# A change to a kernel

A Trainium2 kernel in raw Bass. Each change is traced through the code before it is run; then its result is given, and at the end why.

## The inputs

The reference program's inputs, by name, type and shape:

~~~text
L0_attn_inp: float32 [8, 512, 128]
L0_attn_W_logA: float32 [16, 1, 8]
L0_attn_b_logA: float32 [16, 1]
L0_attn_W_XBC: float32 [16, 136, 8]
L0_attn_b_XBC: float32 [16, 136]
L0_attn_W_gate: float32 [16, 8, 8]
L0_attn_b_gate: float32 [16, 8]
L0_attn_W_out: float32 [128, 128]
L0_attn_b_out: float32 [128]
L0_ffn_wqkv: float32 [2, 128, 1536]
L0_ffn_q_scale: float32 [2, 64]
L0_ffn_k_scale: float32 [2, 64]
L0_ffn_wo: float32 [2, 512, 128]
L0_ffn_ln_g: float32 [2, 128]
L0_ffn_ln_b: float32 [2, 128]
L0_ffn_w1: float32 [2, 128, 682]
L0_ffn_b1: float32 [2, 682]
L0_ffn_w2: float32 [2, 341, 128]
L0_ffn_b2: float32 [2, 128]
~~~

## The kernel

This version passes the check below. Parts that the changes do not touch are left out, as marked.

~~~python
from contextlib import ExitStack
import concourse.bass as bass
from concourse import mybir
F32 = mybir.dt.float32
BF16 = mybir.dt.bfloat16
F32R = mybir.dt.float32r
ALU = mybir.AluOpType
ACT = mybir.ActivationFunctionType
AX = mybir.AxisListType
NB, T, D = 8, 512, 128
P = 128
NT = T // P
MH, CH, NS = 16, D // 16, 64
PAIRS = MH // 2
HQ = 4
XW = 160
PARTS = 80
EPS = 1e-5
HEADS, DH, WIN, DEPTH = 8, 64, 64, 2
HID = D * 4 * 2 // 3
F_QKV, F_O, F_1 = 0, 1536, 2048
F_2 = F_1 + 2 * HID
F_N = F_2 + 3 * P
FADE_N = (NT - 2) * D
OUT_AT, TURN_AT, TURN1_AT, LOG_A_AT = 2, 7, 8, 10
GATE_AT = 6
C_ID, C_CAUSAL, C_MASK, C_MASK0, C_CENTRE, C_NAT, C_OWN, C_HEADS = 0, 128, 256, 384, 512, 640, 768, 1024
C_SCAN = C_HEADS + 2 * MH
C_TAB = C_SCAN + T
C_SEL = C_TAB + 4 * NT * 64
C_N = C_SEL + MH * P
W_B, W_C, W_G, W_LA = 0, 1024, 2048, 2176
W_SPLIT = W_LA + MH
W_X, W_O, W_BB, W_BC, W_BG, W_BLA = (W_SPLIT + n for n in (0, 128, 256, 264, 272, 273))
W_N = W_BLA + 1
def mixer_phase(nc, x, wm, rows, consts, X1, XT, cst, loads, loaded):
    with ExitStack() as ctx:
        def sb(name, shape, dt=F32):
            return ctx.enter_context(nc.sbuf_tensor(name, shape, dt))
        def sem(name):
            return ctx.enter_context(nc.semaphore(name))
        w_rest = sb("m_w_rest", [P, W_N - W_SPLIT])
        w_parts = [sb(f"m_w_part{i}", [P, W_SPLIT], F32R) for i in range(2)]
        bias_x = sb("m_bias_x", [P, D])
        bias_o = sb("m_bias_o", [P, D])
        ident_b = sb("m_ident_b", [P, P], BF16)
        causal_b = sb("m_causal_b", [P, NT, P], BF16)
        nat_b = sb("m_nat_b", [P, P], BF16)
        sel_b = sb("m_sel_b", [P, MH, P], BF16)
        nsel_b = sb("m_nsel_b", [P, MH, P], BF16)
        heads_b = sb("m_heads_b", [P, 2 * MH], BF16)
        half_neg = sb("m_half_neg", [P, NT])
        sums = [sb(f"m_sums{n}", [P, NT]) for n in range(2)]
        mean = [sb(f"m_mean{n}", [P, NT]) for n in range(2)]
        centred = [sb(f"m_centred{n}", [P, NT, D]) for n in range(2)]
        csq = [sb(f"m_csq{n}", [P, NT, D]) for n in range(2)]
# ... lines 57 to 71 left out
        BT = sb("m_BT", [P, PAIRS, T])
        sel_f = BT[:, :, :].rearrange("p a t -> p (a t)")[:, 0:MH * P]
        CT = sb("m_CT", [P, PAIRS, T])
        w_whole = CT[:, :, :].rearrange("p a t -> p (a t)")[:, 0:W_SPLIT]
        decay = sb("m_decay", [P, 4, T])
        AG = sb("m_AG", [P, 4, T])
# ... lines 78 to 86 left out
        psP = [ctx.enter_context(nc.psum_tensor(f"m_ring{i}", [P, 512], F32)) for i in range(2)]
        psD = [ctx.enter_context(nc.psum_tensor(f"m_diff{i}", [P, 512], F32)) for i in range(2)]
        psG = [ctx.enter_context(nc.psum_tensor(f"m_G{i}", [P, 512], F32)) for i in range(2)]
        psY = ctx.enter_context(nc.psum_tensor("m_Y", [P, 512], F32))
        psI = ctx.enter_context(nc.psum_tensor("m_I", [P, 512], F32))
# ... lines 92 to 104 left out
        def counted(name, n):
            return name, sem("m_" + name), n
        s_x, s_const, s_w, s_sel, s_bias = (sem("m_s_" + n) for n in ("x", "const", "w", "sel", "bias"))
        zeroed, converted, split_done = sem("m_zeroed"), sem("m_converted"), sem("m_split_done")
        norm_names = ("mean", "centred", "csq", "ve", "rstd", "xn")
        norm_done = [{k: counted(f"{k}{n}_done", 2 if k in ("mean", "ve") else 1) for k in norm_names} for n in range(2)]
        xT_full, xnT_done, xnT_rest_done = counted("xT_full", 1), counted("xnT_done", 2), counted("xnT_rest_done", 1)
        la_full, la_done, cum_done = counted("la_full", 1), counted("la_done", 1), counted("cum_done", 1)
        part_done = counted("part_done", 4)
        rest_done = counted("rest_done", 2)
        xb_done, xs_done = counted("xb_done", 1), counted("xs_done", 1)
        bc_done, gate_done = counted("bc_done", 2 * PAIRS), counted("gate_done", 1)
        start_done, fade_done = counted("start_done", 1), counted("fade_done", 1)
        diff_full, decay_done = counted("diff_full", MH), counted("decay_done", MH)
        g_full, ag_done, y_full = counted("g_full", MH), counted("ag_done", MH), counted("y_full", MH)
        bt_done, xf_done, delta_done = counted("bt_done", 6), counted("xf_done", 1), counted("delta_done", 3)
        state_done, i_full, mix_done = counted("state_done", 4), counted("i_full", 1), counted("mix_done", 4)
        plus_done, o_full, x1_done = counted("plus_done", 1), counted("o_full", 1), counted("x1_done", 1)
        x1T_full, xT2_done = counted("x1T_full", 1), counted("xT2_done", 1)
        def has(eng, c, s, k=None):
            _, semaphore, n = c
            assert k is None or k > -n
            eng.wait_ge(semaphore, (s + 1) * n + (n if k is None else k))
        read_by = {"X": (xb_done, 1), "gate": (gate_done, 1), "start": (start_done, 1), "fade": (fade_done, 1)}
# ... lines 129 to 131 left out
        read_by |= {f"dS{c}": (delta_done, c + 1) for c in range(NT - 1)}
        def ring_wait_free(eng, name, s):
            b, u = place[name]
            before, k = read_by[held[b][u - 1]]
            has(eng, before, s, k if u else k - before[2])
            return ring_banks[b]
        def ring_wait_full(eng, name, s):
            b, u = place[name]
            eng.wait_ge(ring_full[b], (s + 1) * uses[b] + u + 1)
            return ring_banks[b]
        def filled(mm, name):
            mm.then_inc(ring_full[place[name][0]], 1)
        producers = {
            "pe": [xT_full, la_full, diff_full, g_full, y_full, i_full, o_full, x1T_full],
            "act": [norm_done[0]["csq"], xnT_done, la_done, xs_done, bc_done,
                    start_done, fade_done, decay_done, bt_done, xT2_done],
            "dve": [norm_done[n][k] for n in range(2) for k in ("mean", "centred", "ve", "xn")]
                   + [norm_done[1]["csq"], xnT_rest_done, part_done, gate_done, cum_done, rest_done, xb_done, ag_done,
                      xf_done, delta_done, state_done, mix_done, x1_done],
            "pool": [norm_done[0]["rstd"], norm_done[1]["rstd"], plus_done],
        }
        def credit(eng, who):
            for _, semaphore, n in producers[who]:
                eng.sem_inc(semaphore, n)
        def over_sequences(eng, first, body, last):
            first()
            body(0, False, True)
            with eng.Fori(1, NB - 1) as s:
                body(s, True, True)
            body(NB - 1, True, False)
            last()
        block = ctx.enter_context(nc.Block())
        @block.sync
        def _(sp):
            sp.dma_start(X1[:, 0:NT, :], x[0].rearrange("(t p) d -> p t d", p=P)).then_inc(s_x, 16)
            sp.dma_start(cst[:, :], consts[:, 0:C_TAB]).then_inc(s_const, 16)
            sp.dma_start(w_whole, wm[:, 0:W_SPLIT]).then_inc(s_w, 16)
            sp.dma_start(w_rest[:, :], wm[:, W_SPLIT:]).then_inc(s_w, 16)
            sp.dma_start(sel_f, consts[:, C_SEL:C_N]).then_inc(s_sel, 16)
            sp.dma_start(bias_o[:, :], rows[1:2, :].broadcast_to([P, D])).then_inc(s_bias, 16)
            sp.dma_start(bias_x[:, :], rows[0:1, :].broadcast_to([P, D])).then_inc(s_bias, 16)
            for s in range(1, NB):
                sp.wait_ge(s_x, 16 * s)
# ... lines 175 to 179 left out
        def _(pe):
# ... lines 181 to 184 left out
            def product(out, at, n):
                for i, (wp, xp) in enumerate(((0, 0), (0, 1), (1, 0))):
                    mm = pe.matmul(out, w_parts[wp][:, at:at + n], xnT_parts[xp][:, :], start=(i == 0), stop=(i == 2))
                return mm
            def turn_norm(n, s):
                has(pe, norm_done[n]["xn"], s)
                for t in range(NT):
                    mm = pe.transpose(psI[:, t * P:(t + 1) * P], xn[n][:, t, :], ident)
                mm.then_inc((xT_full, x1T_full)[n][1], 1)
            def turn_first(s):
                has(pe, xT2_done, s - 1, 0)
                has(pe, la_done, s - 1)
                turn_norm(0, s)
            def log_a_of(s):
                has(pe, xnT_rest_done, s)
                pe.wait_ge(s_w, 32)
                pe.wait_ge(split_done, 2)
                product(psI[0:MH, :], W_LA, MH).then_inc(la_full[1], 1)
            def project_out(s):
                has(pe, mix_done, s)
                for t in range(NT):
                    mm = pe.matmul(psI[:, t * P:(t + 1) * P], y_gated[:, t * P:(t + 1) * P],
                                   w_rest[:, W_O - W_SPLIT:W_O - W_SPLIT + D], start=True, stop=True)
                mm.then_inc(o_full[1], 1)
            def turn_second(s):
                has(pe, x1_done, s)
                turn_norm(1, s)
            def intra(h, s):
                g, j = h // HQ, h % HQ
                has(pe, ag_done, s, h + 1)
                if h == 0:
                    has(pe, xs_done, s)
                    has(pe, mix_done, s, 0)
                for c in range(NT):
                    mm = pe.matmul(psY[32 * g:32 * g + 32, c * P:(c + 1) * P],
                                   x_spread[:, c * HQ + g, 32 * j:32 * j + 32], AG[:, h % 4, c * P:(c + 1) * P],
                                   start=(j == 0 and c == 0), stop=(j == HQ - 1), skip_group_check=True)
                mm.then_inc(y_full[1], 1)
            def states(i, s, after):
                if 1 <= i < 7:
                    n = i - 1
                    bank = ring_wait_free(pe, f"Bt{n}", s)
                    for q in range(4):
                        p = (n % 2) * 4 + q
                        mm = pe.transpose(bank[:, q * P:(q + 1) * P], BT[:, p, (n // 2) * P:(n // 2 + 1) * P], ident)
                    filled(mm, f"Bt{n}")
                elif 7 <= i < 10:
                    c = i - 7
                    has(pe, xf_done, s)
                    has(pe, bt_done, s, 2 * c + 2)
                    bank = ring_wait_free(pe, f"dS{c}", s)
                    for p in range(PAIRS):
                        g = p // 2
# ... lines 238 to 257 left out
            def first():
                turn_first(0)
                log_a_of(0)
            def body(s, before, after):
                has(pe, xnT_done, s)
                has(pe, xnT_rest_done, s)
                bank = ring_wait_free(pe, "X", s)
                for t in range(NT):
                    mm = pe.matmul(bank[:, t * P:(t + 1) * P], xnT[:, t * P:(t + 1) * P],
# ... lines 267 to 270 left out
                for p in range(PAIRS):
                    for k, off in (("B", W_B), ("C", W_C)):
                        bank = ring_wait_free(pe, f"{k}{p}", s)
                        filled(product(bank[:, :], off + p * P, P), f"{k}{p}")
                    if before and p == OUT_AT:
                        project_out(s - 1)
                    if before and p == TURN_AT:
                        turn_second(s - 1)
                    if p + 1 == GATE_AT:
                        bank = ring_wait_free(pe, "gate", s)
                        filled(product(bank[:, :], W_G, D), "gate")
                if not before:
                    pe.wait_ge(converted, 6)
                def chunk_sums():
                    has(pe, part_done, s)
                    bank = ring_wait_free(pe, "start", s)
                    filled(pe.matmul(bank[:, :], nat_b[0:PARTS, :], cum_parts[0:PARTS, :], start=True, stop=True), "start")
                    bank = ring_wait_free(pe, "fade", s)
                    for c in range(NT - 1):
                        end = cum_parts[0:PARTS, c * P + P - 1:c * P + P].broadcast_to([PARTS, P])
                        if c:
                            pe.matmul(bank[:, (c - 1) * D:c * D], end, nat_b[0:PARTS, :], start=True, stop=True)
                        to = bank[:, FADE_N + c * MH:FADE_N + (c + 1) * MH]
                        pe.matmul(to, end, heads_b[0:PARTS, 0:MH], start=True, stop=False)
                        mm = pe.matmul(to, cum_parts[0:PARTS, c * P:(c + 1) * P], heads_b[0:PARTS, MH:2 * MH], start=False,
                                       stop=True)
                    filled(mm, "fade")
                for h in range(MH):
                    p, r = h // 2, 64 * (h % 2)
                    has(pe, bc_done, s, 2 * max(p, PAIRS - 2) + 2)
                    has(pe, ag_done, s, h - 1)
                    for c in range(NT):
                        cols = slice(c * P, (c + 1) * P)
                        mm = pe.matmul(psG[h % 2][:, cols], BT[r:r + NS, p, cols], CT[r:r + NS, p, cols],
                                       start=True, stop=True)
                    mm.then_inc(g_full[1], 1)
                    if h == 0:
                        chunk_sums()
                    has(pe, decay_done, s, h - 1)
                    pe.matmul(psD[h % 2][:, :], sel_b[0:PARTS, h, :], cum_parts[0:PARTS, :], start=True, stop=False,
                              skip_group_check=True)
                    pe.matmul(psD[h % 2][:, :], ident_b[:, :], causal_b[:, :, :].rearrange("p c i -> p (c i)"),
                              start=False, stop=False, skip_group_check=True)
                    for c in range(NT):
                        cols = slice(c * P, (c + 1) * P)
                        mm = pe.matmul(psD[h % 2][:, cols], cum_parts[0:PARTS, cols], nsel_b[0:PARTS, h, :],
                                       start=False, stop=(c == NT - 1), skip_group_check=True)
                    mm.then_inc(diff_full[1], 1)
                    if after and h == TURN1_AT:
                        turn_first(s + 1)
                    if after and h == LOG_A_AT:
                        log_a_of(s + 1)
# ... lines 323 to 325 left out
            def last():
                intra(MH - 1, NB - 1)
                project_out(NB - 1)
                turn_second(NB - 1)
            over_sequences(pe, first, body, last)
        @block.scalar
        def _(act):
            credit(act, "act")
            def squares(s):
                done = norm_done[0]
                has(act, done["centred"], s)
                has(act, done["ve"], s, -1)
                act.activation(csq[0][:, :, :], centred[0][:, :, :], ACT.Square).then_inc(done["csq"][1], 1)
            def xnT_of(s):
                has(act, xT_full, s)
                act.activation(xnT_parts[0][:, :], psI[:, :], ACT.Copy).then_inc(xnT_done[1], 1)
                act.activation(xnT[:, :], psI[:, :], ACT.Copy).then_inc(xnT_done[1], 1)
            def log_a_of(s):
                has(act, la_full, s)
                has(act, cum_done, s, 0)
                act.activation(log_a[:, :], psI[0:MH, :], ACT.Identity,
                               bias=w_rest[0:MH, W_BLA - W_SPLIT:W_BLA - W_SPLIT + 1]).then_inc(la_done[1], 1)
            def second_norm(s):
                has(act, x1T_full, s)
                act.activation(XT[:, bass.ds(s * T, T)], psI[:, :], ACT.Copy).then_inc(xT2_done[1], 1)
            def first():
                squares(0)
                act.wait_ge(s_const, 16)
                act.activation(ident_b[:, :], cst[:, C_ID:C_ID + P], ACT.Copy).then_inc(converted, 1)
                act.activation(nat_b[:, :], cst[:, C_NAT:C_NAT + P], ACT.Copy).then_inc(converted, 1)
                act.activation(causal_b[:, :, :], cst[:, C_CAUSAL:C_CAUSAL + P].unsqueeze(1).broadcast_to([P, NT, P]),
                               ACT.Copy).then_inc(converted, 1)
                act.activation(heads_b[:, :], cst[:, C_HEADS:C_HEADS + 2 * MH], ACT.Copy).then_inc(converted, 1)
                act.wait_ge(s_w, 32)
                act.activation(w_parts[0][:, :], w_whole, ACT.Copy).then_inc(split_done, 1)
                xnT_of(0)
                act.wait_ge(s_sel, 16)
                act.activation(sel_b[:, :, :].rearrange("p h i -> p (h i)"), sel_f, ACT.Copy).then_inc(converted, 1)
                log_a_of(0)
                act.activation(nsel_b[:, :, :].rearrange("p h i -> p (h i)"), sel_f, ACT.Copy,
                               scale=-1.0).then_inc(converted, 1)
                act.wait_ge(converted, 6)
                act.wait_ge(zeroed, 3)
            def body(s, before, after):
                has(act, g_full, s, 0)
                has(act, i_full, s, 0)
                for p in range(PAIRS):
                    for k, off, to in (("B", W_BB - W_SPLIT, BT), ("C", W_BC - W_SPLIT, CT)):
                        bank = ring_wait_full(act, f"{k}{p}", s)
                        act.activation(to[:, p, :], bank[:, :], ACT.Silu,
                                       bias=w_rest[:, off + p:off + p + 1]).then_inc(bc_done[1], 1)
                    if p == 1:
                        has(act, xb_done, s)
                        has(act, y_full, s, 0)
                        has(act, xf_done, s, 0)
                        act.activation(x_spread[:, :, :].rearrange("p a (h x) -> p a h x", x=40)[:, :, :, 0:CH],
                                       x_biased[:, :].rearrange("p (a h x) -> p a h x", h=HQ, x=CH),
                                       ACT.Silu).then_inc(xs_done[1], 1)
                    if p == TURN_AT and before:
                        second_norm(s - 1)
                bank = ring_wait_full(act, "start", s)
                has(act, mix_done, s, 0)
                act.activation(from_start[:, :], bank[:, :], ACT.Exp).then_inc(start_done[1], 1)
                bank = ring_wait_full(act, "fade", s)
                has(act, state_done, s, 0)
                act.activation(fades[:, :], bank[:, 0:FADE_N + (NT - 1) * MH], ACT.Exp).then_inc(fade_done[1], 1)
                for h in range(MH):
                    has(act, diff_full, s, h + 1)
                    has(act, ag_done, s, h - 3)
                    act.activation(decay[:, h % 4, :], psD[h % 2][:, :], ACT.Exp).then_inc(decay_done[1], 1)
                    if 1 <= h < 7:
                        n = h - 1
                        bank = ring_wait_full(act, f"Bt{n}", s)
                        has(act, delta_done, s, 0)
                        act.activation(B_tok[:, n // 2, (n % 2) * 512:(n % 2) * 512 + 512], bank[:, :],
                                       ACT.Copy).then_inc(bt_done[1], 1)
                    if after and h == 4:
                        squares(s + 1)
                    if after and h == TURN1_AT:
                        xnT_of(s + 1)
                    if after and h == LOG_A_AT:
                        log_a_of(s + 1)
            def last():
                second_norm(NB - 1)
            over_sequences(act, first, body, last)
        @block.gpsimd
        def _(pool):
# ... lines 413 to 417 left out
            def inverse_root(n, s):
                has(pool, norm_done[n]["ve"], s)
                pool.tensor_tensor(rstd[n][:, :], var_eps[n][:, :], half_neg[:, :],
                                   ALU.pow).then_inc(norm_done[n]["rstd"][1], 1)
            def body(s, before, after):
                if before:
                    inverse_root(1, s - 1)
                pool.wait_ge(s_x, (s + 1) * 16)
                pool.wait_ge(s_bias, 32)
                has(pool, x1_done, s, 0)
                pool.tensor_tensor(x_plus[:, :].rearrange("p (t d) -> p t d", d=D), X1[:, bass.ds(s * NT, NT), :],
                                   bias_o[:, :].unsqueeze(1).broadcast_to([P, NT, D]), ALU.add).then_inc(plus_done[1], 1)
                if after:
                    inverse_root(0, s + 1)
            over_sequences(pool, lambda: inverse_root(0, 0), body, lambda: inverse_root(1, NB - 1))
        @block.vector
        def _(dve):
            credit(dve, "dve")
            def norm(n, s, step):
                done = norm_done[n]
                tiles = X1[:, bass.ds(s * NT, NT), :]
                def spread(v):
                    return v.unsqueeze(2).broadcast_to([P, NT, D])
# ... lines 441 to 451 left out
                elif step == 2:
                    has(dve, done["csq"], s)
                    dve.tensor_reduce(square_sums[n][:, :], csq[n][:, :, :], AX.X, ALU.add).then_inc(done["ve"][1], 1)
                    has(dve, done["ve"], s, 1)
                    dve.tensor_scalar(var_eps[n][:, :], square_sums[n][:, :], 1 / D, EPS, ALU.mult,
# ... lines 457 to 462 left out
            def rest_of_xnT(s):
                has(dve, xnT_done, s)
                has(dve, gate_done, s - 1)
                dve.tensor_tensor(xnT_parts[1][:, :], psI[:, :], xnT_parts[0][:, :].bitcast(F32),
                                  ALU.subtract).then_inc(xnT_rest_done[1], 1)
            def cumulate(s):
                has(dve, part_done, s, 0)
                has(dve, rest_done, s, 0)
                has(dve, la_done, s)
                dve.tensor_tensor_scan(cum[:, :], cst[0:MH, C_SCAN:C_SCAN + T], log_a[:, :], 0.0, ALU.mult,
                                       ALU.add).then_inc(cum_done[1], 1)
            def combine(s, step):
                if step == 0:
# ... lines 476 to 486 left out
            def add_output(s):
                has(dve, plus_done, s)
                has(dve, o_full, s)
                dve.tensor_tensor(X1[:, bass.ds(s * NT, NT), :], psI[:, :].rearrange("p (t d) -> p t d", d=D),
                                  x_plus[:, :].rearrange("p (t d) -> p t d", d=D), ALU.add).then_inc(x1_done[1], 1)
                has(dve, x1_done, s)
                for step in range(4):
                    norm(1, s, step)
                    if step == 1:
                        has(dve, norm_done[1]["centred"], s)
                        dve.tensor_tensor(csq[1][:, :, :], centred[1][:, :, :], centred[1][:, :, :],
                                          ALU.mult).then_inc(norm_done[1]["csq"][1], 1)
            def states(i, s):
                if i == 0:
# ... lines 501 to 512 left out
                elif i in (11, 12):
# ... lines 514 to 519 left out
                    dve.tensor_tensor(halves(state[:, c, :, :]), halves(state[:, c - 1, :, :]),
                                      fades[:, (c - 1) * D:c * D].rearrange("p (g x) -> p g x", x=32).unsqueeze(2)
                                      .broadcast_to([P, HQ, 2, 32]), ALU.mult).then_inc(state_done[1], 1)
                    has(dve, state_done, s, 2 * c - 1)
                    dve.tensor_tensor(state[:, c, :, :], state[:, c, :, :], delta[:, c, :, :],
                                      ALU.add).then_inc(state_done[1], 1)
            def first():
                dve.wait_ge(s_x, 16)
                for step in range(4):
                    norm(0, 0, step)
                dve.wait_ge(split_done, 1)
                dve.tensor_tensor(w_parts[1][:, :], w_whole, w_parts[0][:, :].bitcast(F32),
                                  ALU.subtract).then_inc(split_done, 1)
                rest_of_xnT(0)
                dve.wait_ge(s_const, 16)
                cumulate(0)
                dve.wait_ge(zeroed, 3)
                dve.wait_ge(s_bias, 32)
            def body(s, before, after):
                bank = ring_wait_full(dve, "X", s)
                has(dve, xs_done, s, 0)
                dve.tensor_tensor(x_biased[:, :].rearrange("p (t d) -> p t d", d=D),
                                  bank[:, :].rearrange("p (t d) -> p t d", d=D),
                                  bias_x[:, :].unsqueeze(1).broadcast_to([P, NT, D]), ALU.add).then_inc(xb_done[1], 1)
                has(dve, fade_done, s, 0)
                has(dve, diff_full, s, 0)
                has(dve, rest_done, s, 0)
                has(dve, cum_done, s)
                dve.tensor_copy(cum_parts[0:MH, :], cum[:, :]).then_inc(part_done[1], 1)
                if before:
                    combine(s - 1, 0)
                has(dve, part_done, s, 1)
                dve.tensor_tensor(rest1[:, :], cum[:, :], cum_parts[0:MH, :], ALU.subtract).then_inc(rest_done[1], 1)
                if before:
                    combine(s - 1, 1)
                has(dve, rest_done, s, 1)
                dve.tensor_copy(part2[:, :], rest1[:, :]).then_inc(part_done[1], 1)
                dve.tensor_copy(cum_parts[32:32 + MH, :], rest1[:, :]).then_inc(part_done[1], 1)
                has(dve, part_done, s, 2)
                dve.tensor_tensor(rest2[:, :], rest1[:, :], part2[:, :], ALU.subtract).then_inc(rest_done[1], 1)
                has(dve, rest_done, s, 2)
                dve.tensor_copy(cum_parts[64:64 + MH, :], rest2[:, :]).then_inc(part_done[1], 1)
                if before:
                    add_output(s - 1)
                bank = ring_wait_full(dve, "gate", s)
                has(dve, mix_done, s, 0)
                dve.tensor_scalar(gate[:, :], bank[:, :], w_rest[:, W_BG - W_SPLIT:W_BG - W_SPLIT + 1], None,
                                  ALU.add).then_inc(gate_done[1], 1)
                for h in range(MH):
                    has(dve, g_full, s, h + 1)
                    has(dve, decay_done, s, h + 1)
                    has(dve, y_full, s, h - 3)
                    dve.tensor_tensor(AG[:, h % 4, :], psG[h % 2][:, :], decay[:, h % 4, :],
                                      ALU.mult).then_inc(ag_done[1], 1)
                    states(h, s)
                    if after:
                        if h == 1:
                            dve.wait_ge(s_x, (s + 2) * 16)
                        if h in (1, 2, 4, 6):
                            norm(0, s + 1, (1, 2, 4, 6).index(h))
                        if h == TURN1_AT:
                            rest_of_xnT(s + 1)
                        if h == LOG_A_AT + 1:
                            cumulate(s + 1)
            def last():
                combine(NB - 1, 0)
                combine(NB - 1, 1)
                add_output(NB - 1)
            over_sequences(dve, first, body, last)
def layers_phase(nc, wf, consts, X1, XT, given, out):
    with ExitStack() as ctx:
        def sb(name, shape, dt=F32):
            return ctx.enter_context(nc.sbuf_tensor(name, shape, dt))
        def ps(name):
            return ctx.enter_context(nc.psum_tensor(name, [P, 512], F32))
        def sem(name):
            return ctx.enter_context(nc.semaphore(name))
        cst, w0, vec, scales, loaded, loads = given
# ... lines 598 to 621 left out
        ident_b = sb("f_ident_b", [P, P], BF16)
# ... lines 623 to 625 left out
        PT = sb("f_PT", [P, 8, P])
# ... lines 627 to 641 left out
        def counted(name, n):
            return sem("f_" + name), n
        s_setup, converted = sem("f_s_setup"), sem("f_converted")
# ... lines 645 to 681 left out
        def credit(eng, who):
            for semaphore, n in producers[who]:
                eng.sem_inc(semaphore, n)
        def has(eng, c, G, k=None):
            l, s = G
            assert k is None or k > -c[1]
            eng.wait_ge(c[0], (l * NB + s + 1) * c[1] + (c[1] if k is None else k))
        def f_bank(eng, name, G):
            i = names.index(name)
            before, k = f_order[names[i - 1]]
            has(eng, before, G, k if i else k - before[1])
            return psF
        def f_wait(eng, name, G):
            has(eng, f_full, G, names.index(name) + 1)
            return psF
        def place(l, n):
            return divmod(l * NB + n, NB) if 0 <= l * NB + n < DEPTH * NB else None
        def tile_back(l, s, t, back):
            ds, at = divmod(t - back, NT)
            G = place(l, s + ds) if isinstance(s, int) else (l, s + ds)
            return G and (G, at)
        def seq_back(l, s, back):
            return place(l, s - back) if isinstance(s, int) else (l, s - back)
# ... lines 705 to 707 left out
        def f_slot(l, s, t, n, do):
            if (t, n) in slots:
                name, back = slots[t, n]
                G = seq_back(l, s, back)
                if G:
                    do(name, G)
        def over_layers(eng, body, after=lambda l, s: None):
            for l in range(DEPTH):
                for s in (0, 1):
                    body(l, s)
                    after(l, s)
                with eng.Fori(2, NB - 1) as s:
                    body(l, s)
                body(l, NB - 1)
            for s in (NB, NB + 1):
                body(DEPTH - 1, s)
        def rows_of(c):
            return min(P, HID - c * P)
        block = ctx.enter_context(nc.Block())
        @block.sync
        def _(sp):
# ... lines 729 to 732 left out
            def body(l, s):
                for t in range(NT):
                    now = tile_back(l, s, t, 0)
                    if now:
                        G, u = now
                        has(sp, v_done, G, u + 1)
                        has(sp, pv_full, G, 2 * u - 6)
                        sp.dma_start(V_prev[WIN:P, u, :, :], V_here[0:WIN, u, :, :]).then_inc(shift_done[u][0], 16)
                        if u < NT - 1:
                            has(sp, pv_full, G, 2 * u - 4)
                            sp.dma_start(V_prev[0:WIN, u + 1, :, :], V_here[WIN:P, u, :, :]).then_inc(shift_done[u][0], 16)
                G = seq_back(l, s, 2)
                if G and G[0] == DEPTH - 1:
                    has(sp, out_done, G)
                    sp.dma_start(out[bass.ds(G[1], 1)].rearrange("a (t p) d -> p (a t) d", p=P),
                                 X1[:, bass.ds(G[1] * NT, NT), :]).then_inc(s_out, 16)
# ... lines 749 to 751 left out
        def _(pe):
# ... lines 753 to 755 left out
            def first_bias(l):
                for c in range(6):
                    r, at = rows_of(c % 3), F_1 + (c // 3) * HID + (c % 3) * P
                    mm = pe.matmul(psF[0:r, c:c + 1], w[l][:, at:at + r], vec[:, l, 7:8], start=True, stop=True)
                mm.then_inc(b1_full, 1)
            first_bias(0)
            pe.wait_ge(converted, 3)
            def after(l, s):
                if s == 1 and l + 1 < DEPTH:
                    pe.wait_ge(w_loaded, 16 * (DEPTH - 1))
                    has(pe, h2n_done, (l, 0))
                    first_bias(l + 1)
            def product(out, stationary, moving):
                for i, (a, b) in enumerate(((0, 0), (0, 1), (1, 0))):
                    mm = pe.matmul(out, stationary(a), moving(b), start=(i == 0), stop=(i == 2))
                return mm
            def half(name, G):
# ... lines 773 to 803 left out
                else:
                    has(pe, h2n_rest_done, G)
                    if name == "g0":
                        pe.wait_ge(w1s_done, 3 * (G[0] + 1))
                        pe.wait_ge(b1_done, 2 * min(DEPTH, G[0] + 2))
                    c = int(name[1])
                    r, at = rows_of(c), (HID if name[0] == "g" else 0) + c * P
# ... lines 811 to 820 left out
                        def project(out, at):
                            return product(out, lambda a: hT_parts[a][:, u * P:(u + 1) * P],
                                           lambda b: wqkv_parts[b][:, G[0], at:at + 512])
# ... lines 824 to 900 left out
        def _(act):
            credit(act, "act")
            act.wait_ge(s_setup, 9)
            def shifted(dst, G, done):
                act.activation(dst[0:64, :], XT[0:64, bass.ds(G[1] * T, T)], ACT.Copy)
                act.activation(dst[64:P, 1:T], XT[64:P, bass.ds(G[1] * T, T - 1)],
                               ACT.Copy).then_inc(done[0], 1)
            def tokens_of(G):
                if G[0]:
                    has(act, y_done, (G[0] - 1, G[1]))
                shifted(hT_parts[0], G, hT_done)
            def first_part_wqkv(l):
                if l:
                    act.wait_ge(w_loaded, 16 * (DEPTH - 1))
                act.activation(wqkv_parts[0][:, l, :], w[l][:, 0:F_O], ACT.Copy).then_inc(wqkv_done, 1)
            def first_part_w1(l):
                if l:
                    act.wait_ge(w1s_done, 3 * l)
                act.activation(w1s[:, :], w[l][:, F_1:F_1 + 2 * HID], ACT.Copy, scale=vec[:, l, 6:7]).then_inc(w1s_done, 1)
                act.wait_ge(w1s_done, l * 3 + 1)
                act.activation(w1s_parts[0][:, l, :], w1s[:, :], ACT.Copy).then_inc(w1s_done, 1)
            act.activation(ident_b[:, :], ident, ACT.Copy).then_inc(converted, 1)
            for i, at in enumerate((C_MASK0, C_MASK)):
                act.activation(masks_b[:, i, :], cst[:, at:at + P], ACT.Copy).then_inc(converted, 1)
            act.wait_ge(loaded, loads)
            tokens_of((0, 0))
            first_part_wqkv(0)
            def after(l, s):
                if (l, s) == (0, 0):
                    first_part_w1(0)
                elif s == 1 and l + 1 < DEPTH:
                    first_part_wqkv(l + 1)
                    first_part_w1(l + 1)
            def half(name, G):
# ... lines 935 to 937 left out
                elif name == "centre":
                    bank = f_wait(act, name, G)
                    has(act, h2n_done, G, 0)
                    act.activation(h2c[:, :], bank[:, :], ACT.Copy).then_inc(h2c_done[0], 1)
                    act.activation(h2sq[:, :], bank[:, :], ACT.Square).then_inc(h2sq_done[0], 1)
                elif name == "rstd":
                    has(act, h2n_done, G)
                    has(act, hid_done, G, 0)
                    act.activation(h2n_parts[0][:, :], h2n[:, :], ACT.Copy).then_inc(h2n_first_done[0], 1)
                elif name[0] == "g":
                    bank, c = f_wait(act, name, G), int(name[1])
# ... lines 949 to 952 left out
            def body(l, s):
                for t in range(NT):
                    now, b1, b2, b3 = (tile_back(l, s, t, k) for k in range(4))
                    if now:
                        G, u = now
                        def take(half_of, bank, full):
                            has(act, full, G, u + 1)
                            has(act, sin_done, G, 2 * u - half_of)
                            act.activation(qk[:, half_of, :], bank[:, :], ACT.Copy).then_inc(qk_done[0], 1)
                            has(act, ssq_done, G, 3 * u - 1 - half_of)
                            act.activation(sq[:, half_of, :], bank[:, :], ACT.Square).then_inc(sq_done[0], 1)
                        take(1, ps0, k_full)
                        has(act, v_full, G, u + 1)
                        heads = ps1[:, :].rearrange("p (h d) -> p h d", d=DH)
                        has(act, shift_done[u], G, 0)
                        act.activation(V_here[:, u, :, 0:DH], heads, ACT.Copy).then_inc(v_done[0], 1)
                    if b2:
                        for e in range(2):
                            h = slice(e * 4, e * 4 + 4)
                            has(act, less_done, b2[0], 2 * b2[1] + e + 1)
                            has(act, pt_full, b2[0], 2 * b2[1] + e - 1)
                            act.activation(probs[:, h, :], less[:, h, :], ACT.Exp).then_inc(probs_done[0], 1)
                    f_slot(l, s, t, 1, half)
                    if now:
                        take(0, ps2, q_full)
                    if b2:
                        G, u = b2
                        has(act, pv_full, G, 2 * u)
                        for e in range(2):
                            has(act, pt_full, G, 2 * u + e + 1)
                            act.activation(PT[:, e * 4:e * 4 + 4, :], psS[e][:, :].rearrange("p (a b) -> p a b", a=4),
                                           ACT.Copy).then_inc(pt_done[0], 1)
                    f_slot(l, s, t, 2, half)
                    if b1:
                        G, u = b1
                        has(act, sim_full, G, 2 * u)
                        has(act, tq_full, G, u + 1)
                        act.activation(qT[:, :, :], ps0[:, :].rearrange("p (a b) -> p a b", a=4),
                                       ACT.Copy).then_inc(tq_done[0], 1)
                        has(act, tk_full, G, u + 1)
                        act.activation(kT[:, :, WIN + u * P:WIN + (u + 1) * P], ps1[:, :].rearrange("p (a b) -> p a b", a=4),
                                       ACT.Copy).then_inc(tk_done[0], 1)
                    if t == NT - 1 and seq_back(l, s, -1):
                        tokens_of(seq_back(l, s, -1))
                    if b3:
                        G, u = b3
                        has(act, ot_full, G, u + 1)
                        act.activation(oT[:, :, u * P:(u + 1) * P], ps2[:, :].rearrange("p (a b) -> p a b", a=4),
                                       ACT.Copy).then_inc(ot_done[0], 1)
                    f_slot(l, s, t, 3, half)
                    f_slot(l, s, t, 4, half)
# ... lines 1004 to 1014 left out
            def half(name, G):
                if name == "var":
                    has(pool, ve_done, G)
                    has(pool, h2n_done, G, 0)
                    pool.tensor_tensor(rstd[:, :], var_eps[:, :], half_neg[:, 0:NT], ALU.pow).then_inc(rstd_done[0], 1)
            def body(l, s):
                for t in range(NT):
                    now = tile_back(l, s, t, 0)
                    if not now:
                        f_slot(l, s, t, 2, half)
                    else:
                        G, u = now
                        for n, i in ((1, 1), (2, 0)):
                            if n == 2:
                                f_slot(l, s, t, 2, half)
                            part = slice(i * 512, (i + 1) * 512)
                            has(pool, sin_done, G, 2 * u + n)
                            has(pool, tk_full, G, u)
                            pool.tensor_tensor(qk_n[:, part], by_cos[:, part], by_sin[:, part],
                                               ALU.add).then_inc(rot_done[0], 1)
                        has(pool, ssq_done, G, 3 * u + 3)
                        has(pool, unit_done, G, u)
                        pool.tensor_tensor(rnorm[:, :], ssq_c[:, :], half_neg[:, :], ALU.pow).then_inc(rnorm_done[0], 1)
                        has(pool, rot_done, G, 2 * u + 2)
                        has(pool, rnorm_done, G, u + 1)
                        heads = qk_n[:, :].rearrange("p (h d) -> p h d", d=DH)
                        pool.tensor_tensor(heads, heads, rnorm[:, :].unsqueeze(2).broadcast_to([P, 2 * HEADS, DH]),
                                           ALU.mult).then_inc(unit_done[0], 1)
            over_layers(pool, body)
        @block.vector
        def _(dve):
# ... lines 1046 to 1048 left out
            def rest_of_wqkv(l):
                dve.wait_ge(wqkv_done, 2 * l + 1)
                dve.tensor_tensor(wqkv_parts[1][:, l, :], w[l][:, 0:F_O], wqkv_parts[0][:, l, :].bitcast(F32),
                                  ALU.subtract).then_inc(wqkv_done, 1)
            def rest_of_w1(l):
                dve.wait_ge(w1s_done, 3 * l + 2)
                dve.tensor_tensor(w1s_parts[1][:, l, :], w1s[:, :], w1s_parts[0][:, l, :].bitcast(F32),
                                  ALU.subtract).then_inc(w1s_done, 1)
            def tables(l):
                for i in range(2):
                    scale = scales[:, l, i:i + 1, :].broadcast_to([P, NT, DH])
                    dve.tensor_tensor(cos_t[:, l, :, i, :], tab[:, 2 * i, :, :], scale, ALU.mult).then_inc(tab_done, 1)
                    for a, b in ((0, 32), (32, 0)):
                        dve.tensor_tensor(sin_t[:, l, :, i, a:a + 32], tab[:, 2 * i + 1, :, a:a + 32],
                                          scale[:, :, b:b + 32], ALU.mult).then_inc(tab_done, 1)
            def rest_of_hT(G):
                has(dve, hT_done, G)
                if G[0]:
                    has(dve, y_done, (G[0] - 1, G[1]))
                dve.tensor_tensor(hT_parts[1][0:64, :], XT[0:64, bass.ds(G[1] * T, T)],
                                  hT_parts[0][0:64, :].bitcast(F32), ALU.subtract)
                dve.tensor_tensor(hT_parts[1][64:P, 1:T], XT[64:P, bass.ds(G[1] * T, T - 1)],
                                  hT_parts[0][64:P, 1:T].bitcast(F32), ALU.subtract).then_inc(hT_rest_done[0], 1)
            def first_bias(l):
                dve.wait_ge(b1_full, l + 1)
                r = rows_of(2)
                b1 = vec[:, l, 0:6].rearrange("p (a c) -> p a c", c=3)
                b1_to = b1s[:, l, :].rearrange("p (a c) -> p a c", c=3)
                b1_ps = psF[:, 0:6].rearrange("p (a c) -> p a c", a=2, c=3)
                dve.tensor_tensor(b1_to[:, :, 0:2], b1_ps[:, :, 0:2], b1[:, :, 0:2], ALU.add).then_inc(b1_done, 1)
                dve.tensor_tensor(b1_to[0:r, :, 2:3], b1_ps[0:r, :, 2:3], b1[0:r, :, 2:3], ALU.add).then_inc(b1_done, 1)
# ... lines 1080 to 1084 left out
            def after(l, s):
                if (l, s) == (0, 0):
                    rest_of_w1(0)
                elif s == 1 and l + 1 < DEPTH:
                    rest_of_wqkv(l + 1)
                    rest_of_w1(l + 1)
                    first_bias(l + 1)
                    tables(l + 1)
            def cols(G):
                return bass.ds(G[1] * T, T)
# ... lines 1095 to 1125 left out
            def body(l, s):
                for t in range(NT):
# ... lines 1128 to 1152 left out
                    if now:
# ... lines 1154 to 1156 left out
                        has(dve, rnorm_done, G, u)
                        dve.tensor_scalar(ssq_c[:, :], ssq[:, :], 1e-24, None, ALU.max).then_inc(ssq_done[0], 1)
                    else:
                        f_slot(l, s, t, 2, half)
# ... lines 1161 to 1176 left out
                    if b1:
                        G, u = b1
                        for e in range(2):
# ... lines 1180 to 1182 left out
                            scores = psS[e][:, :].rearrange("p (a b) -> p a b", a=4)
                            dve.tensor_reduce(top[:, h], scores, AX.X, ALU.max).then_inc(top_done[0], 1)
                            has(dve, top_done, G, 2 * u + e + 1)
                            dve.tensor_tensor(less[:, h, :], scores, top[:, h].unsqueeze(2).broadcast_to([P, 4, P]),
                                              ALU.subtract).then_inc(less_done[0], 1)
                    f_slot(l, s, t, 4, half)
                    if t == NT - 1 and seq_back(l, s, 1):
                        G = seq_back(l, s, 1)
# ... lines 1191 to 1194 left out
def program(nc, x, wm, rows, wf, vecs, qk_scales, consts, out):
    with ExitStack() as top:
        def sb(name, shape):
            return top.enter_context(nc.sbuf_tensor(name, shape, F32))
        X1, XT = sb("X1", [P, NB * NT, D]), sb("XT", [P, NB * T])
        cst = sb("const", [P, C_TAB])
        w0, vec = sb("f_w0", [P, F_N]), sb("f_vec", [P, DEPTH, 9])
        scales = sb("f_scales", [P, DEPTH, 2, DH])
        loaded = top.enter_context(nc.semaphore("f_loaded"))
# ... lines 1204 to 1208 left out
        given = cst, w0, vec, scales, loaded, 16 * len(loads)
        mixer_phase(nc, x, wm, rows, consts, X1, XT, cst, loads, loaded)
        layers_phase(nc, wf, consts, X1, XT, given, out)
def constants():
    import numpy as np
    f = np.float32
    c = np.zeros((P, C_N), f)
    j, i = np.arange(P)[:, None], np.arange(P)[None, :]
    c[:, C_ID:C_ID + P] = j == i
    c[:, C_CAUSAL:C_CAUSAL + P] = np.where(j > i, f(-1e30), f(0))
    q, k = j % 64, i
    ok = np.where(k < 64, q <= k, k - 64 <= q)
    c[:, C_MASK:C_MASK + P] = np.where(ok, f(0), f(-1e30))
    c[:, C_MASK0:C_MASK0 + P] = np.where(ok & ((j >= 64) | (k >= 64)), f(0), f(-1e30))
    c[:, C_CENTRE:C_CENTRE + P] = (j == i) - f(1 / D)
    head = np.arange(D) // CH
    for part in range(3):
        for h in range(MH):
            r = 32 * part + h
# ... lines 1228 to 1249 left out
def kernel(**inputs):
# ... lines 1251 to 1289 left out
    args = [nc.dram_tensor(k, v.shape, mybir.dt.from_np(v.dtype), kind="ExternalInput").ap() for k, v in arrays.items()]
    out = nc.dram_tensor("out", (NB, T, D), F32, kind="ExternalOutput").ap()
# ... lines 1292 to 1295 left out
~~~

## The check

Each version is built for the chip and then run in the instruction-level simulator with its race detector on. The run must end, and the outputs must be finite and agree with the reference within bounds. A version can fail by a data race, a semaphore race, a deadlock, NaN or inf, wrong values, a read of memory that it has not written, or a refusal by the build. The simulator fills memory that was never written with NaN and refuses most reads of bytes that still belong to an earlier tile.

## Change 1, to the kernel above

~~~diff
--- before.py
+++ after.py
@@ -43,8 +43,6 @@
         w_parts = [sb(f"m_w_part{i}", [P, W_SPLIT], F32R) for i in range(2)]
         bias_x = sb("m_bias_x", [P, D])
         bias_o = sb("m_bias_o", [P, D])
-        ident_b = sb("m_ident_b", [P, P], BF16)
-        causal_b = sb("m_causal_b", [P, NT, P], BF16)
         nat_b = sb("m_nat_b", [P, P], BF16)
         sel_b = sb("m_sel_b", [P, MH, P], BF16)
         nsel_b = sb("m_nsel_b", [P, MH, P], BF16)
@@ -116,6 +114,7 @@
         bc_done, gate_done = counted("bc_done", 2 * PAIRS), counted("gate_done", 1)
         start_done, fade_done = counted("start_done", 1), counted("fade_done", 1)
         diff_full, decay_done = counted("diff_full", MH), counted("decay_done", MH)
+        causal_done = counted("causal_done", MH)
         g_full, ag_done, y_full = counted("g_full", MH), counted("ag_done", MH), counted("y_full", MH)
         bt_done, xf_done, delta_done = counted("bt_done", 6), counted("xf_done", 1), counted("delta_done", 3)
         state_done, i_full, mix_done = counted("state_done", 4), counted("i_full", 1), counted("mix_done", 4)
@@ -146,7 +145,7 @@
             "act": [norm_done[0]["csq"], xnT_done, la_done, xs_done, bc_done,
                     start_done, fade_done, decay_done, bt_done, xT2_done],
             "dve": [norm_done[n][k] for n in range(2) for k in ("mean", "centred", "ve", "xn")]
-                   + [norm_done[1]["csq"], xnT_rest_done, part_done, gate_done, cum_done, rest_done, xb_done, ag_done,
+                   + [norm_done[1]["csq"], xnT_rest_done, part_done, gate_done, cum_done, rest_done, xb_done, causal_done, ag_done,
                       xf_done, delta_done, state_done, mix_done, x1_done],
             "pool": [norm_done[0]["rstd"], norm_done[1]["rstd"], plus_done],
         }
@@ -280,7 +279,7 @@
                         bank = ring_wait_free(pe, "gate", s)
                         filled(product(bank[:, :], W_G, D), "gate")
                 if not before:
-                    pe.wait_ge(converted, 6)
+                    pe.wait_ge(converted, 4)
                 def chunk_sums():
                     has(pe, part_done, s)
                     bank = ring_wait_free(pe, "start", s)
@@ -309,8 +308,6 @@
                     has(pe, decay_done, s, h - 1)
                     pe.matmul(psD[h % 2][:, :], sel_b[0:PARTS, h, :], cum_parts[0:PARTS, :], start=True, stop=False,
                               skip_group_check=True)
-                    pe.matmul(psD[h % 2][:, :], ident_b[:, :], causal_b[:, :, :].rearrange("p c i -> p (c i)"),
-                              start=False, stop=False, skip_group_check=True)
                     for c in range(NT):
                         cols = slice(c * P, (c + 1) * P)
                         mm = pe.matmul(psD[h % 2][:, cols], cum_parts[0:PARTS, cols], nsel_b[0:PARTS, h, :],
@@ -351,10 +348,7 @@
             def first():
                 squares(0)
                 act.wait_ge(s_const, 16)
-                act.activation(ident_b[:, :], cst[:, C_ID:C_ID + P], ACT.Copy).then_inc(converted, 1)
                 act.activation(nat_b[:, :], cst[:, C_NAT:C_NAT + P], ACT.Copy).then_inc(converted, 1)
-                act.activation(causal_b[:, :, :], cst[:, C_CAUSAL:C_CAUSAL + P].unsqueeze(1).broadcast_to([P, NT, P]),
-                               ACT.Copy).then_inc(converted, 1)
                 act.activation(heads_b[:, :], cst[:, C_HEADS:C_HEADS + 2 * MH], ACT.Copy).then_inc(converted, 1)
                 act.wait_ge(s_w, 32)
                 act.activation(w_parts[0][:, :], w_whole, ACT.Copy).then_inc(split_done, 1)
@@ -364,7 +358,7 @@
                 log_a_of(0)
                 act.activation(nsel_b[:, :, :].rearrange("p h i -> p (h i)"), sel_f, ACT.Copy,
                                scale=-1.0).then_inc(converted, 1)
-                act.wait_ge(converted, 6)
+                act.wait_ge(converted, 4)
                 act.wait_ge(zeroed, 3)
             def body(s, before, after):
                 has(act, g_full, s, 0)
@@ -566,8 +560,12 @@
                 dve.tensor_scalar(gate[:, :], bank[:, :], w_rest[:, W_BG - W_SPLIT:W_BG - W_SPLIT + 1], None,
                                   ALU.add).then_inc(gate_done[1], 1)
                 for h in range(MH):
+                    has(dve, decay_done, s, h + 1)
+                    chunks = decay[:, h % 4, :].rearrange("p (c i) -> p c i", i=P)
+                    dve.tensor_tensor(chunks, chunks, cst[:, C_CAUSAL:C_CAUSAL + P].unsqueeze(1).broadcast_to([P, NT, P]),
+                                      ALU.min).then_inc(causal_done[1], 1)
                     has(dve, g_full, s, h + 1)
-                    has(dve, decay_done, s, h + 1)
+                    has(dve, causal_done, s, h + 1)
                     has(dve, y_full, s, h - 3)
                     dve.tensor_tensor(AG[:, h % 4, :], psG[h % 2][:, :], decay[:, h % 4, :],
                                       ALU.mult).then_inc(ag_done[1], 1)
@@ -1215,7 +1213,7 @@
     c = np.zeros((P, C_N), f)
     j, i = np.arange(P)[:, None], np.arange(P)[None, :]
     c[:, C_ID:C_ID + P] = j == i
-    c[:, C_CAUSAL:C_CAUSAL + P] = np.where(j > i, f(-1e30), f(0))
+    c[:, C_CAUSAL:C_CAUSAL + P] = np.where(j > i, f(0), f(np.inf))
     q, k = j % 64, i
     ok = np.where(k < 64, q <= k, k - 64 <= q)
     c[:, C_MASK:C_MASK + P] = np.where(ok, f(0), f(-1e30))
~~~

### Trace

1. The diff, hunk by hunk.
   - SBUF `ident_b` [128,128] and `causal_b` [128,4,128], both BF16, go from the mixer.
   - A semaphore `causal_done`, 16 per sequence, appears.
   - It joins the `dve` list used by `credit`.
   - PE waits for `converted` 4 instead of 6.
   - The identity-by-mask matmul into `psD[h % 2]` goes.
   - Two ACT conversions go.
   - The ACT wait becomes `converted` 4.
   - DVE gains an in-place `min` on `decay[:, h % 4, :]` against `cst[:, C_CAUSAL:...]`, and the `decay_done` wait moves up.
   - The constant becomes 0 for j > i and +inf elsewhere.

2. Counts on `converted`. The ACT increments left in `first` are `nat_b`, `heads_b`, `sel_b` and `nsel_b`: 4. The old total was those plus `ident_b` and `causal_b`: 6. Both printed waits now ask for 4, the full total, so neither can pass after a different subset. `pe.wait_ge(converted, 3)` in the other phase uses `f_converted`, a separate semaphore with its own three increments.

3. Removed names. The transposes use `ident`, not `ident_b`. The layers phase allocates its own `f_ident_b`. No printed mixer line still names `ident_b` or `causal_b`. Some mixer lines are left out, `combine` and parts of `states` among them; these are not guessed at.

4. The psD group after the removal. For h=0 the first matmul has `start=True` and writes all 512 columns of psD[0]. Then c=0..3 add over columns 0-127, 128-255, 256-383 and 384-511 with `start=False`, the last with `stop=True`. The Trainium skill's PSUM page says `first_mm` clears the written bits of the bank and overwrites, and later matmuls add where the bit is set. The first matmul set every column, so all four add. The result is cum_i - cum_j without the mask. The moving operand spans 512 columns, one bank. The removed matmul had no wait of its own; `has(pe, decay_done, s, h - 1)` still stands before the group, so psD[h%2] is reused only after the exp of h-2.

5. Initial and running values of `causal_done`. The name is new and unique, and only DVE increments it. Credit adds 16. At s=0, h=0 the increment gives 17 and the wait is `(0+1)*16 + 1` = 17. At h=7 both are 24; at h=15 both are 32. At s=3, h=5 the value is 16+48+6 = 70 and the wait is 64+6 = 70. At s=7, h=15 both are 144. The wait demands completion of exactly the min just issued, which the same-engine read needs. No other increment can meet it.

6. Does DVE's min race with ACT's exp? `has(dve, decay_done, s, h + 1)` precedes the min: at s=0, h=0 it asks 17, after the first exp. In the other direction ACT rewrites slot h%4 at head h+4, waiting `ag_done` for h+1. For h=4 that is one completed AG product, which itself started after `causal_done` covered the min on slot 0. Across the boundary, s+1, h=0 asks for `(s+2)*16 - 3`, thus 13 products of sequence s, the last being h=12, also slot 0. Slot 3 at h=3 asks all 16, including h=15. The in-place overwrite is ordered on both sides.

7. Could moving the wait create a cycle? For h the PE issues G(h), then the psD matmuls of h. G(h) needs `ag_done` h-1 and psD(h) needs `decay_done` h-1, both about earlier heads. ACT's exp(h) needs diff(h) and `ag_done` h-3. DVE then runs min(h) and AG(h). At h=0 the chunk-sums work sits between G and diff, but DVE waited for `decay_done` there before too, and all `part_done` increments precede the loop. `ring_wait_free` for "start" and "fade" concerns ACT reads placed before ACT's head loop. At h=8 PE runs `turn_first(s + 1)` after diff(8); DVE's min(8) needs only the exp of diff(8), so `rest_of_xnT` is not put ahead of it. No cycle is formed.

8. Operand shapes and engines. `chunks` is [128,4,128] FP32 and the mask broadcast is [128,4,128] with a zero step on the chunk dimension. All three operands are in SBUF starting at partition 0, so the two inputs start in one quadrant. Output and first input are identical patterns. A `tensor_tensor` has no 2-port mode, so element order is not split in halves and the exact in-place overlap is safe. Only one PSUM input appears in the following product.

9. Is the mask present when first read? `dve.wait_ge(s_const, 16)` stands in `first`, before any body. The DMA loads columns 0 to C_TAB and the mask lies at 128 to 255. The table is DRAM data, written whole; SBUF falls by 256 + 1024 bytes per partition.

10. Orientation. G has BT as stationary, so partition is j and column is i. Likewise psD gives +cum_i and -cum_j. For j > i, min(exp, 0) = 0, since exp is nonnegative; for j <= i, min(exp, inf) = exp. The old path gave exp(-1e30 + ...) = 0 and exp(diff + 0). The products agree, and AG receives only finite values when the kept exponentials are finite.

11. Does the unmasked exp make trouble? For j > i the exponent is minus the sum of up to 127 `log_a` values. If it passes about 88, exp gives +inf. The min turns +inf into 0 before the multiplication, so inf*0 never occurs. NaN would need a NaN in psD, and its inputs are finite sums. An intermediate +inf in `decay`, and the +inf in `cst`, remain. The stated check asks for finite outputs, and also lists NaN or inf as a failure; whether an internal inf is refused is not shown by a printed line. Hidden parts of `kernel` might set that.

12. Other readers of the infinite columns. The printed uses of `cst` are C_NAT, C_HEADS, C_SCAN, C_MASK0, C_MASK and identity slices, none overlapping 128-255. No matmul sees inf, so no 0*inf arises there.

13. Weighing. Synchronisation, shape, PSUM and counts close. The riskiest new access is the in-place write on `decay`; it is closed by `has(dve, causal_done, s, h + 1)` together with ACT's `ag_done` wait. The remaining risk is a strict finiteness check on the inf constant or the overflowing exp. The forecast is a pass, with E as the alternative.

Verdict before the run: it passes the check (chance of passing: 70 in 100).

### Result

The version produced NaN or inf.

~~~text
NonfiniteError: consts has 8256 nonfinite elements, 4.113520408163265%
~~~

## Trying a fix

Steps 11 and 13 named this risk. The 8256 elements are the +inf entries with j <= i, 128*129/2; the percentage gives 200704 elements, 128 by `C_TAB` = 1568, the `cst` load. The repair needs a finite ceiling above every kept exponential.

~~~diff
--- before.py
+++ after.py
@@ -1214,5 +1214,5 @@
     j, i = np.arange(P)[:, None], np.arange(P)[None, :]
     c[:, C_ID:C_ID + P] = j == i
-    c[:, C_CAUSAL:C_CAUSAL + P] = np.where(j > i, f(0), f(np.inf))
+    c[:, C_CAUSAL:C_CAUSAL + P] = np.where(j > i, f(0), f(3e38))
     q, k = j % 64, i
     ok = np.where(k < 64, q <= k, k - 64 <= q)
~~~

3e38 is finite in FP32 and close to its maximum, so `min` leaves practically every finite kept exponential unchanged and still gives 0 for j > i. Counts and space do not move. The risk left is a second fault hidden by the first: the exp now runs unmasked, and for j > i a strongly negative sum of `log_a` could overflow in `decay` before the `min`. The left-out input scaling decides that. Chance of passing: 72 in 100.

The patched version passed the check.

The pass confirms that a finite bound ends the refusal. It only quiets the check: apart from values above 3e38, the `min` gives what it gave with +inf, and no output was shown to be wrong before. 3e38 stands in for +inf, and the change is kept whole: the mask matmul stays out and the `min` stays. It gives up exact neutrality, since a kept exponential above 3e38 would be clipped. The run covers only the check's inputs, so it does not prove that the unmasked exp can never overflow; the patched version was not run on a chip.

## Why change 1 failed

The deciding rule comes from the message: a nonfinite value that a DMA reads as float32 from an input is refused, even if it never reaches an output. The access is the DMA `sp.dma_start(cst[:, :], consts[:, 0:C_TAB])`: the message names `consts`, and its percentage fits the 128 by 1568 elements that this DMA reads. It needs no `min` to have run.

Before the change the table held `f(-1e30)` and `f(0)` there, both finite, and the mask was added before the exp.

A chip would likely not be harmed: the DMA copies bytes, and min against +inf leaves its other operand by ordinary arithmetic. No chip run is shown.

The trace in hindsight. Step 11 went wrong in its weighing. It noted "An intermediate +inf in `decay`, and the +inf in `cst`, remain", then said that "whether an internal inf is refused is not shown by a printed line", and step 13 forecast a pass. The failure list names "NaN or inf" without limiting it to outputs. An infinite constant is read by the `cst` DMA on every schedule, so the printed diff and that list should have weighed for a failure, though no printed line states the rule for inputs.

Step 12 asked only whether another printed use of `cst` overlaps the infinite columns and whether a matmul could meet the inf. Its remark that no 0*inf arises there is not the error; it left out the DMA, which reads the infinite columns of `consts`.

Step 10's algebra, with zeros for j > i and unchanged values elsewhere, holds, but it answers a question about outputs only. Steps 5 to 7 on semaphores hold. The overflow that step 11 feared in the unmasked exp remains possible in the patched version for other inputs; the run reported none for the check's.

To carry over. When a change puts inf or NaN into an input of the kernel, for whatever purpose, check every access that reads it, the loading DMA included, against the finiteness rule. Do not stop at showing that the outputs stay finite.
